# A change to a kernel

A Trainium2 kernel in raw Bass. Each change is traced through the code before it is run; then its result is given, and at the end why.

## The inputs

From the reference program:

~~~python
kernel_name = 'mk_decoder_postln_d1_seqx_r8_56c187'
~~~

The reference program's inputs, by name, type and shape:

~~~text
x: float32 [16, 128, 128]
ctx_1024: float32 [16, 128, 128]
L0_attn_W_Q: float32 [16, 64, 128]
L0_attn_b_Q: float32 [16, 64]
L0_attn_W_K: float32 [16, 64, 128]
L0_attn_b_K: float32 [16, 64]
L0_attn_W_V: float32 [16, 64, 128]
L0_attn_b_V: float32 [16, 64]
L0_attn_W_O: float32 [16, 128, 64]
L0_attn_b_O: float32 [128]
L0_xattn_Wq: float32 [1024, 128]
L0_xattn_bq: float32 [1024]
L0_xattn_Wk: float32 [1024, 128]
L0_xattn_bk: float32 [1024]
L0_xattn_Wv: float32 [1024, 128]
L0_xattn_bv: float32 [1024]
L0_xattn_Wo: float32 [128, 1024]
L0_xattn_bo: float32 [128]
L0_ffn_routing_token: float32 [128]
L0_ffn_light_gamma: float32 [128]
L0_ffn_light_w1: float32 [128, 64]
L0_ffn_light_b1: float32 [64]
L0_ffn_light_w2: float32 [64, 128]
L0_ffn_light_b2: float32 [128]
L0_ffn_heavy_gamma: float32 [128]
L0_ffn_heavy_w1: float32 [128, 512]
L0_ffn_heavy_b1: float32 [512]
L0_ffn_heavy_w2: float32 [512, 128]
L0_ffn_heavy_b2: float32 [128]
~~~

## The kernel

This version passes the check below. Parts that the changes do not touch are left out, as marked.

~~~python
from contextlib import ExitStack
import concourse.bass as bass
from concourse import mybir
B, T, D = 16, 128, 128
H, DH = 16, 64
HD = H * DH
NC = HD // 128
HALF = T // 2
IH, J, K = 2, 4, 8
FH, FL = 512, 64
NF = FH // 128 + 1
GB = 4
BANK = 512
EPS = 1e-5
NG = B // GB
def build(nc, x_nat, x_t, ctx_t, w_qk, w_v, w_o, b_qk, b_v, b_o,
          w2_q, w2_k, w2_v, w2_o, b2_q, b2_k, b2_v, b2_o,
          w_up, g_light, g_heavy, w_down, w_down_light, b_up, bd_light, bd_heavy,
          ident_in, perm_in, mask_in, own_j_in, out):
    fp32 = mybir.dt.float32
    fp32r = mybir.dt.float32r
    ALU = mybir.AluOpType
    ACT = mybir.ActivationFunctionType
    AX = mybir.AxisListType
    ctx = ExitStack()
    with ctx:
        def sb(name, shape, dtype=fp32):
            return ctx.enter_context(nc.sbuf_tensor(name, shape, dtype))
        def sem(name):
            return ctx.enter_context(nc.semaphore(name))
        wqk_hi, wqk_lo = (sb("wqk_" + part, [128, 2 * HD], fp32r) for part in ("hi", "lo"))
        wv_hi, wv_lo = (sb("wv_" + part, [128, HD], fp32r) for part in ("hi", "lo"))
        wk2_hi, wk2_lo = (sb("wk2_" + part, [128, HD], fp32r) for part in ("hi", "lo"))
        wv2_hi, wv2_lo = (sb("wv2_" + part, [128, HD], fp32r) for part in ("hi", "lo"))
        wo = sb("wo", [128, NC * D])
        wq2 = sb("wq2", [128, HD])
        wo2 = sb("wo2", [128, K * D])
        wup = sb("wup", [128, FH + FL])
        wdn = sb("wdn", [128, (NF - 1) * D])
        wdl = sb("wdl", [FL, D])
        bqk = sb("bqk", [128, 2 * NC])
        bv = sb("bv", [128, NC])
        bo_row = sb("bo_row", [128, D])
        bq2 = sb("bq2", [128, NC])
        bk2 = sb("bk2", [128, NC])
        bv2_row = sb("bv2_row", [128, HD])
        bo2_row = sb("bo2_row", [128, D])
# ... lines 48 to 56 left out
        eps = sb("eps", [128, 4])
        xg, xg_hi, xg_lo = sb("xg", [128, GB * T]), sb("xg_hi", [128, GB * T], fp32r), sb("xg_lo", [128, GB * T], fp32r)
        cg, cg_hi, cg_lo = sb("cg", [128, GB * T]), sb("cg_hi", [128, GB * T], fp32r), sb("cg_lo", [128, GB * T], fp32r)
        xres = [sb(f"xres{i}", [T, D]) for i in range(2)]
        qt = sb("qt", [128, NC * GB * T])
        kt = sb("kt", [128, NC * GB * T])
        v = [sb(f"v{i}", [T, HD]) for i in range(2)]
        p = sb("p", [T, H * T])
# ... lines 65 to 67 left out
        pt = sb("pt", [T, H * T])
        ot = sb("ot", [128, NC * T])
        t1 = sb("t1", [T, D])
        st1 = sb("st1", [T, 6])
# ... lines 72 to 79 left out
        v2s = sb("v2s", [T, HD])
        v2 = sb("v2", [128, J * 2 * IH * DH])
        s2 = sb("s2", [128, IH * K * H])
        p2 = sb("p2", [128, IH * K * H])
# ... lines 84 to 93 left out
        x2 = sb("x2", [T, D])
# ... lines 95 to 103 left out
        st3 = sb("st3", [T, GB * 6])
        mv3 = sb("mv3", [T, GB * 2])
        ve3 = sb("ve3", [T, GB])
        rs3 = sb("rs3", [T, GB])
        wqk, wv, wk2, wv2 = pt, p, ot, v2
        ps = ctx.enter_context(nc.psum_tensor("ps", [128, 8 * BANK], fp32))
        def bank(n, cols=BANK, banks=1):
            return ps[:, n * BANK:n * BANK + (banks - 1) * BANK + cols]
        T_BANK = [7, 0, 1, 6]
        V_BANK = [7, 0]
        PV_BANK = [1, 6]
        S_BANK = [7, 0, 1, 6]
        V2, O, PT2, X1T, PV2, Q2, O2, S2 = [2, 3], 4, 5, 2, [3, 4], [5, 2], 3, 4
        BLOCK_BANKS = {"A": [3, 4, 5, 2], "B": [2, 3, 4, 5], "C": [2, 3, 4, 5], "D": [2, 3, 4, 5],
                       "E": [2, 3, 4, 5], "F": [2, 3, 4, 5]}
        def dve_count(group, blk, r):
            return 8 * group + 2 * "ABCD".index(blk) + r + 1
        def k2_dve_count(group, blk, r):
            return 4 * group + 2 * "EF".index(blk) + r + 1
        def k2_act_count(group, blk, r):
            return 4 * group + 2 * "EF".index(blk) + r - 1
        def k2_half(c, h2, ih, src):
            return (kb[64 * ih:64 * ih + 64, :].rearrange("p (b t e g) -> p b t e g", b=GB, e=2, g=H)[:, :, :, ih, 2 * c + h2],
                    src.rearrange("p (b e t) -> p b e t", b=GB, e=2)[64 * h2:64 * h2 + 64, :, ih, :])
        def ot2_half(ih):
            return (ot2[:].rearrange("p (k h e) -> p k h e", k=K, h=H)[:, :, :, ih * J:(ih + 1) * J].rearrange("p k h j -> p j k h"),
                    bank(PV2[ih]).rearrange("p (j k h) -> p j k h", j=J, k=K))
        def act_count(group, blk, r):
            return 8 * group + 2 * "ABCD".index(blk) + r - 1
        H_BANK, X2T_BANK, Y_BANK = [0, 1], 6, 7
        in_xres = [sem(f"in_xres{i}") for i in range(2)]
# ... lines 135 to 154 left out
        x_hi, x_lo, c_hi, c_lo, w_hi, w_lo = (sem(n) for n in ("x_hi", "x_lo", "c_hi", "c_lo", "w_hi", "w_lo"))
        mm_qk, mm_v, mm_s, mm_t, mm_pv, mm_o = (sem(n) for n in ("mm_qk", "mm_v", "mm_s", "mm_t", "mm_pv", "mm_o"))
        mm_x1t, mm_k2, mm_q2, mm_v2, mm_s2 = (sem(n) for n in ("mm_x1t", "mm_k2", "mm_q2", "mm_v2", "mm_s2"))
        mm_pt2, mm_pv2, mm_o2, mm_x2t = (sem(n) for n in ("mm_pt2", "mm_pv2", "mm_o2", "mm_x2t"))
# ... lines 159 to 169 left out
        sum2x_ready, stats2_ready, mv2_ready, ve2_ready, rs2_ready = (
            sem(n) for n in ("sum2x_ready", "stats2_ready", "mv2_ready", "ve2_ready", "rs2_ready"))
        x2_ready, ss_ready, ssm_ready, rn_ready, xn_ready, xnt_ready, x2b_ready = (
            sem(n) for n in ("x2_ready", "ss_ready", "ssm_ready", "rn_ready", "xn_ready", "xnt_ready", "x2b_ready"))
        own_picked, zeroed, half_set, bq_scaled, wup_scaled, bd_summed = (sem(n) for n in ("own_picked", "zeroed", "half_set", "bq_scaled", "wup_scaled", "bd_summed"))
        ht_ready, y_read, stats3_ready, mv3_ready, ve3_ready, rs3_ready, out_ready = (
            sem(n) for n in ("ht_ready", "y_read", "stats3_ready", "mv3_ready", "ve3_ready", "rs3_ready", "out_ready"))
        block = ctx.enter_context(nc.Block())
        FIRST_LOOPED, LAST_LOOPED, LAST = 3, 14, B + 1
        def run_steps(eng, step):
            for s in range(FIRST_LOOPED):
                step(s, s // 2, s // GB, s % GB, s < B, 1 <= s <= B, s >= 2)
            with eng.Fori(0, (LAST_LOOPED + 1 - FIRST_LOOPED) // GB) as i:
                for n in range(FIRST_LOOPED, FIRST_LOOPED + GB):
                    step(GB * i + n, GB // 2 * i + n // 2, i + n // GB, n % GB, True, True, True)
            for s in range(LAST_LOOPED + 1, LAST):
                step(s, s // 2, s // GB, s % GB, s < B, 1 <= s <= B, s >= 2)
        SPLITS = ([(wqk, wqk_hi, wqk_lo, u, in_wqk[u]) for u in range(4)] + [(wv, wv_hi, wv_lo, u, in_wv) for u in range(2)] +
# ... lines 188 to 190 left out
        def _(sp):
# ... lines 192 to 196 left out
            for tile, src, s_in in ((wk2[:], w2_k, in_wk2), (bk2[:], b2_k, in_bqk2), (bq2[:], b2_q, in_bqk2),
# ... lines 198 to 200 left out
                sp.dma_start(tile, src).then_inc(s_in, 16)
            def step(s, h, g, phase, a, bc, d):
                b_par = 1 - phase % 2
                if phase == 3 and not isinstance(s, int):
                    sp.wait_ge(x_lo, g + 1)
                    sp.dma_start(xg[:], x_t[bass.ds(g + 1, 1)].rearrange("g p t -> p (g t)")).then_inc(in_xg, 16)
                    sp.wait_ge(c_lo, g + 1)
                    sp.dma_start(cg[:], ctx_t[bass.ds(g + 1, 1)].rearrange("g p t -> p (g t)")).then_inc(in_cg, 16)
                if a and bc and not (isinstance(s, int) and s == B - 1):
                    sp.wait_ge(sum1_ready, s)
                    sp.dma_start(xres[b_par][:], x_nat[bass.ds(s + 1, 1)].rearrange("b p t -> p (b t)")).then_inc(in_xres[b_par], 16)
                if bc:
                    if d:
                        sp.wait_ge(mm_pv2, 2 * s - 2)
                    else:
                        sp.wait_ge(v2s_ready, 2 * s)
                    for pp in range(2):
                        for j in range(J):
                            for ih in range(IH):
                                first = (ih * K * 2 + pp) * J + j
                                col = ((pp * J + j) * IH + ih) * DH
                                sp.dma_start(v2[:, col:col + DH],
                                             v2s[first:first + (K - 1) * 2 * J + 1:2 * J, :].rearrange("k (g d) -> k g d", g=H)
                                             ).then_inc(v2_moved, 16)
# ... lines 225 to 232 left out
        def _(pool):
# ... lines 234 to 250 left out
            def softmax2(s):
                pool.wait_ge(mx2_ready, s - 1)
                nc.gpsimd.tensor_tensor(s2v, s2v, mx2[:].unsqueeze(2).to_broadcast([128, IH * K, H]),
                                        ALU.subtract).then_inc(sub2_ready, 1)
                pool.wait_ge(inv2_ready, s - 1)
                nc.gpsimd.tensor_tensor(p2[:].rearrange("p (e k g) -> p k e g", e=IH, k=K),
                                        s2[:].rearrange("p (k e g) -> p k e g", k=K, e=IH),
                                        inv2[:].rearrange("p (k e) -> p k e", k=K).unsqueeze(3).to_broadcast([128, K, IH, H]),
                                        ALU.mult).then_inc(p2_ready, 1)
            def rstd2(s):
                pool.wait_ge(mv2_ready, s - 1)
                nc.gpsimd.tensor_tensor(ve2[:], mv2[:, 1:2], eps[:, 0:1], ALU.add).then_inc(ve2_ready, 1)
                pool.wait_ge(ve2_ready, s - 1)
                nc.gpsimd.tensor_tensor(rs2[:], ve2[:], minus_half[:, 0:1], ALU.pow).then_inc(rs2_ready, 1)
            def rms2(s):
                pool.wait_ge(ssm_ready, s - 1)
                nc.gpsimd.tensor_tensor(rn[:], ssm[:], minus_half[:, 0:1], ALU.pow).then_inc(rn_ready, 1)
                nc.gpsimd.tensor_tensor(x2b[:, bass.ds((s - 2) * D, D)], x2[:], bdl_row[:], ALU.add).then_inc(x2b_ready, 1)
            def step(s, h, g, phase, a, bc, d):
                par, b_par = phase % 2, 1 - phase % 2
                if a:
                    pool.wait_ge(in_xres[par], 16 * (h + 1))
                    nc.gpsimd.tensor_tensor(xres[par][:], xres[par][:], bo_row[:], ALU.add).then_inc(xres_ready, 1)
                if d:
                    softmax2(s)
                if bc:
                    pool.wait_ge(mv1_ready, s)
                    nc.gpsimd.tensor_tensor(ve1[:], mv1[:, 1:2], eps[:, 0:1], ALU.add).then_inc(ve1_ready, 1)
# ... lines 279 to 301 left out
                nc.gpsimd.tensor_tensor(rs3[:], ve3[:], minus_half[:], ALU.pow).then_inc(rs3_ready, 1)
        @block.scalar
        def _(act):
            act.dma_start(bqk[:], b_qk).then_inc(in_bqk, 16)
            act.dma_start(xres[0][:], x_nat[0]).then_inc(in_xres[0], 16)
            def split_hi(n):
                tile, hi, _, u, loaded = SPLITS[n]
                act.wait_ge(loaded, 16)
                nc.scalar.activation(hi[:, u * BANK:(u + 1) * BANK], tile[:, u * BANK:(u + 1) * BANK], ACT.Copy).then_inc(w_hi, 1)
            def x_high(group):
                act.wait_ge(in_xg, 16 * group + 16)
                nc.scalar.activation(xg_hi[:], xg[:], ACT.Copy).then_inc(x_hi, 1)
            def c_high(group):
                act.wait_ge(in_cg, 16 * group + 16)
                nc.scalar.activation(cg_hi[:], cg[:], ACT.Copy).then_inc(c_hi, 1)
            def qk_out(group, blk):
                for r in (2, 3):
                    u = 4 * "ABCD".index(blk) + r
                    dst = (qt if u < NC else kt)[:, (u % NC) * GB * T:(u % NC + 1) * GB * T]
                    act.wait_ge(mm_qk, 16 * group + u + 1)
                    nc.scalar.activation(dst, bank(BLOCK_BANKS[blk][r]), ACT.Identity, bias=bqk[:, u:u + 1],
                                         scale=DH ** -0.5 if u < NC else 1.0).then_inc(qk_by_act, 1)
            def k2_out(group, blk):
                for r in (2, 3):
                    c = 4 * "EF".index(blk) + r
                    act.wait_ge(mm_k2, 8 * group + c + 1)
                    for h2 in range(2):
                        for ih in range(IH):
                            dst, src = k2_half(c, h2, ih, bank(BLOCK_BANKS[blk][r]))
                            last = nc.scalar.activation(dst, src, ACT.Identity, bias=bk2[64 * h2:64 * h2 + 64, c:c + 1])
                    last.then_inc(k2_by_act, 1)
            def exp2(s):
                act.wait_ge(sub2_ready, s - 1)
                nc.scalar.activation(s2[:], s2[:], ACT.Exp, scale=DH ** -0.5).then_inc(exp2_ready, 1)
            def regrouped(s):
                act.wait_ge(mm_pv2, 2 * (s - 2) + 1)
                dst, src = ot2_half(0)
                nc.scalar.activation(dst, src, ACT.Copy).then_inc(ot2_by_act, 1)
            def normed_x2(s):
                act.wait_ge(rn_ready, s - 1)
                nc.scalar.activation(xn[:], x2[:], ACT.Copy, scale=rn[:, 0:1]).then_inc(xn_ready, 1)
            def x2_transposed(s, where):
                act.wait_ge(mm_x2t, s - 1)
                nc.scalar.activation(xnt[:, bass.ds((s - 2) * T, T)], bank(where, T), ACT.Copy).then_inc(xnt_ready, 1)
            def step(s, h, g, phase, a, bc, d):
                par, b_par = phase % 2, 1 - phase % 2
                def transposed(u):
                    act.wait_ge(mm_t, 4 * s - 4 + u + 1)
                    nc.scalar.activation(pt[:, u * BANK:(u + 1) * BANK], bank(T_BANK[u]), ACT.Copy).then_inc(pt_ready, 1)
                def exponentials(q):
                    act.wait_ge(max_ready, 4 * s + q + 1)
                    for pos in range(4):
                        hd = 8 * (q // 2) + 2 * pos + q % 2
                        last = nc.scalar.activation(p[:, hd * T:(hd + 1) * T], bank(S_BANK[q])[:, pos * T:(pos + 1) * T], ACT.Exp,
                                                    bias=neg_max[:, hd:hd + 1], accum_out=row_sum[:, hd:hd + 1])
                    last.then_inc(exp_ready, 1)
                static = isinstance(s, int)
                if static and s == 0:
                    x_high(0)
                    split_hi(0)
                    split_hi(1)
                    split_hi(2)
                    act.wait_ge(bq_scaled, 1)
                    qk_out(0, "A")
                    split_hi(3)
                    qk_out(0, "B")
                    split_hi(4)
                    split_hi(5)
                if bc:
                    transposed(0)
                    transposed(1)
                if phase == 0 and a:
                    qk_out(g, "C")
                if bc:
                    transposed(2)
                    transposed(3)
                if d:
                    exp2(s)
                if phase == 0 and a:
                    qk_out(g, "D")
                if phase == 1 and a:
                    k2_out(g, "F")
                if a:
                    for u in range(2):
                        act.wait_ge(mm_v, 2 * s + u + 1)
                        nc.scalar.activation(v[par][:, u * BANK:(u + 1) * BANK], bank(V_BANK[u]), ACT.Copy).then_inc(v_ready, 1)
                if static and s == 0:
                    c_high(0)
                    split_hi(6)
                    split_hi(7)
                if not static or s > 2:
                    normed_x2(s - 1)
                    x2_transposed(s - 1, V_BANK[0])
                if a:
                    exponentials(0)
                if phase == 0 and bc and a:
                    act.wait_ge(mm_v2, 2 * s)
                    c_high(g)
                if bc:
                    act.wait_ge(mm_x1t, s)
                    nc.scalar.activation(x1t[:], bank(X1T, T), ACT.Copy).then_inc(x1t_ready, 1)
                if a:
                    exponentials(1)
                if phase == 3 and not static:
                    act.wait_ge(mm_v, 2 * s + 2)
                    x_high(g + 1)
                if d:
                    regrouped(s)
                if a:
                    exponentials(2)
                    exponentials(3)
                if phase == 3 and not static:
                    qk_out(g + 1, "A")
                if static and s == 0:
                    split_hi(8)
                    split_hi(9)
                if phase == 3 and not static:
                    qk_out(g + 1, "B")
                if phase == 0 and a:
                    if static and s == 0:
# ... lines 422 to 426 left out
            for g in range(B // GB):
                for c in range(NF):
# ... lines 429 to 437 left out
                    if (g, c) == (2, 4):
                        x2_transposed(LAST, X2T_BANK)
                    m = 128 if c < NF - 1 else FL
                    act.wait_ge(mm_h, NF * g + c + 1)
                    nc.scalar.activation(ht[c][0:m, :], bank(H_BANK[(NF * g + c) % 2])[0:m, :], ACT.Gelu,
                                         bias=bup[0:m, c:c + 1]).then_inc(ht_ready, 1)
        @block.vector
        def _(dve):
            dve.wait_ge(in_bqk, 16)
            nc.vector.tensor_scalar(bqk[:, 0:NC], bqk[:, 0:NC], DH ** -0.5, None, ALU.mult).then_inc(bq_scaled, 1)
            dve.wait_ge(bq_scaled, 1)
            s2v = s2[:].rearrange("p (i g) -> p i g", g=H)
            def split_lo(n):
                tile, hi, lo, u, _ = SPLITS[n]
                cols = slice(u * BANK, (u + 1) * BANK)
                dve.wait_ge(w_hi, n + 1)
                nc.vector.tensor_tensor(lo[:, cols], tile[:, cols], hi[:, cols].bitcast(fp32), ALU.subtract).then_inc(w_lo, 1)
            def x_low(group):
                dve.wait_ge(x_hi, group + 1)
                nc.vector.tensor_tensor(xg_lo[:], xg[:], xg_hi[:].bitcast(fp32), ALU.subtract).then_inc(x_lo, 1)
            def c_low(group):
                dve.wait_ge(c_hi, group + 1)
                nc.vector.tensor_tensor(cg_lo[:], cg[:], cg_hi[:].bitcast(fp32), ALU.subtract).then_inc(c_lo, 1)
            def qk_out(group, blk):
                for r in (0, 1):
                    u = 4 * "ABCD".index(blk) + r
                    dst = (qt if u < NC else kt)[:, (u % NC) * GB * T:(u % NC + 1) * GB * T]
                    dve.wait_ge(mm_qk, 16 * group + u + 1)
                    nc.vector.tensor_scalar(dst, bank(BLOCK_BANKS[blk][r]), DH ** -0.5 if u < NC else 1.0, bqk[:, u:u + 1],
                                            ALU.mult, ALU.add).then_inc(qk_by_dve, 1)
            def k2_out(group, blk):
                for r in (0, 1):
                    c = 4 * "EF".index(blk) + r
                    dve.wait_ge(mm_k2, 8 * group + c + 1)
                    for h2 in range(2):
                        for ih in range(IH):
                            dst, src = k2_half(c, h2, ih, bank(BLOCK_BANKS[blk][r]))
                            last = nc.vector.tensor_scalar(dst, src, bk2[64 * h2:64 * h2 + 64, c:c + 1], None, ALU.add)
                    last.then_inc(k2_by_dve, 1)
            def regrouped(s):
                dve.wait_ge(mm_pv2, 2 * (s - 2) + 2)
                dst, src = ot2_half(1)
                nc.vector.tensor_copy(dst, src).then_inc(ot2_by_dve, 1)
            def max2(s):
                dve.wait_ge(s2_ready, s - 1)
                nc.vector.reduce_max(mx2[:], s2v, AX.X).then_inc(mx2_ready, 1)
            def sums2(s):
                dve.wait_ge(exp2_ready, s - 1)
                nc.vector.reduce_sum(sum2[:], s2v, AX.X).then_inc(sum2_ready, 1)
                dve.wait_ge(sum2_ready, s - 1)
                nc.vector.reciprocal(inv2[:], sum2[:]).then_inc(inv2_ready, 1)
            def block_diagonal(s, ih):
                dve.wait_ge(mm_pt2, s - 1)
                o = pb[:, ih * 1024:(ih + 1) * 1024].rearrange("p (q k h) -> p q k h", q=2 * J, k=K)
                i = bank(PT2)[:, ih * 128:(ih + 1) * 128].rearrange("p (q h) -> p q h", h=H)
                nc.vector.tensor_tensor(o, i.unsqueeze(2).to_broadcast([128, 2 * J, K, H]),
                                        mask[:].unsqueeze(1).unsqueeze(3).to_broadcast([128, 2 * J, K, H]),
                                        ALU.mult).then_inc(pb_ready, 1)
            def stats2(s, par):
                dve.wait_ge(mm_o2, s - 1)
                dve.wait_ge(x1b_ready, s - 1)
                nc.vector.tensor_tensor(t2[:], bank(O2, D), x1b[par][:], ALU.add).then_inc(sum2x_ready, 1)
                dve.wait_ge(sum2x_ready, s - 1)
                nc.vector.bn_stats(st2[:], t2[:]).then_inc(stats2_ready, 1)
                dve.wait_ge(bq_scaled, 1)
                dve.wait_ge(stats2_ready, s - 1)
                nc.vector.bn_aggr(mv2[:], st2[:]).then_inc(mv2_ready, 1)
            def x2_out(s):
                dve.wait_ge(rs2_ready, s - 1)
                nc.vector.tensor_scalar(x2[:], t2[:], mv2[:, 0:1], rs2[:, 0:1], ALU.subtract, ALU.mult).then_inc(x2_ready, 1)
                dve.wait_ge(x2_ready, s - 1)
                nc.vector.tensor_tensor_reduce(out=sq[:], in0=x2[:], in1=x2[:], scale=1.0, scalar=0.0,
                                               op0=ALU.mult, op1=ALU.add, accum_out=ss[:, 0:1]).then_inc(ss_ready, 1)
                dve.wait_ge(ss_ready, s - 1)
                nc.vector.tensor_scalar(ssm[:], ss[:], 1e-24, None, ALU.max).then_inc(ssm_ready, 1)
            def step(s, h, g, phase, a, bc, d):
                par, b_par = phase % 2, 1 - phase % 2
                static = isinstance(s, int)
                def q2_out(u):
                    dve.wait_ge(mm_q2, 2 * s - 2 + u + 1)
                    src = bank(Q2[u]).rearrange("p (c e t) -> p c e t", c=4, e=2)
                    for h2 in range(2):
                        rows = slice(64 * h2, 64 * h2 + 64)
                        for ih in range(IH):
                            o = qt2[64 * ih:64 * ih + 64, :].rearrange("p (t h) -> p t h", h=H)[:, :, 8 * u + h2:8 * u + 8:2]
                            last = nc.vector.tensor_tensor(o, src[rows, :, ih, :].rearrange("p c t -> p t c"),
                                                           bq2[rows, 4 * u:4 * u + 4].unsqueeze(1).to_broadcast([64, HALF, 4]), ALU.add)
                    last.then_inc(q2_ready, 1)
                def score_max(q):
                    first = 8 * (q // 2) + q % 2
                    dve.wait_ge(mm_s, 4 * s + q + 1)
                    nc.vector.reduce_max(neg_max[:, first:first + 7:2], bank(S_BANK[q]).rearrange("p (h k) -> p h k", h=4),
                                         AX.X, negate=True).then_inc(max_ready, 1)
                if static and s == 0:
                    x_low(0)
                    split_lo(0)
                    split_lo(1)
                    split_lo(2)
                    qk_out(0, "A")
                    split_lo(3)
                    qk_out(0, "B")
                    split_lo(4)
                    split_lo(5)
                if d:
                    max2(s)
                if phase == 0 and a:
                    qk_out(g, "C")
                if d:
                    sums2(s)
                if phase == 0 and a:
                    qk_out(g, "D")
                if phase == 1 and a:
                    k2_out(g, "F")
                if static and s == 0:
                    c_low(0)
                    split_lo(6)
                    split_lo(7)
                if bc:
                    if static and s == 1:
                        dve.wait_ge(in_bv, 16)
                    for u in range(2):
                        dve.wait_ge(mm_pv, 2 * s - 2 + u + 1)
                        nc.vector.tensor_tensor(ot[:, u * BANK:(u + 1) * BANK].rearrange("p (c t) -> p c t", c=4),
# ... lines 561 to 581 left out
                    block_diagonal(s, 0)
                if a:
                    score_max(0)
                if bc:
                    dve.wait_ge(rs1_ready, s)
                    nc.vector.tensor_scalar(x1[:], t1[:], mv1[:, 0:1], rs1[:, 0:1], ALU.subtract, ALU.mult).then_inc(x1_ready, 1)
                if a:
                    score_max(1)
                if d:
                    block_diagonal(s, 1)
                if a:
                    score_max(2)
                    score_max(3)
                if phase == 3 and not static:
                    x_low(g + 1)
                if phase == 0 and a and bc:
                    c_low(g)
                if bc:
                    if static and s == 1:
                        dve.wait_ge(in_own_j, 16)
                    q2_out(0)
                if d:
                    regrouped(s)
                if a:
                    dve.wait_ge(exp_ready, 4 * s + 2)
                    nc.vector.reciprocal(row_inv[:, 0:8], row_sum[:, 0:8]).then_inc(inv_ready, 1)
                if bc:
                    q2_out(1)
                if phase == 3 and not static:
                    qk_out(g + 1, "A")
                if a:
                    dve.wait_ge(exp_ready, 4 * s + 4)
                    nc.vector.reciprocal(row_inv[:, 8:16], row_sum[:, 8:16]).then_inc(inv_ready, 1)
                if d:
                    stats2(s, par)
                if d:
                    x2_out(s)
                if bc:
                    dve.wait_ge(mm_s2, s)
                    scores = bank(S2, BANK, 2).rearrange("p (k j n) -> p k j n", k=K, j=J)
                    own = s2[:].rearrange("p (k n) -> p k n", k=K)
                    nc.vector.tensor_scalar(own, scores[:, :, 0], own_j[:, 0:1], None, ALU.mult).then_inc(own_picked, 1)
                    for j in range(1, J):
                        dve.wait_ge(own_picked, (J - 1) * s - (J - 1) + j)
                        nc.vector.scalar_tensor_tensor(out=own, in0=scores[:, :, j], scalar=own_j[:, j:j + 1], in1=own,
                                                       op0=ALU.mult, op1=ALU.add).then_inc(own_picked if j < J - 1 else s2_ready, 1)
                if static and s == 0:
                    split_lo(8)
                    split_lo(9)
                    dve.wait_ge(in_bqk2, 32)
                    dve.wait_ge(zeroed, 1)
                if phase == 0 and a:
                    k2_out(g, "E")
                if phase == 3 and not static:
                    qk_out(g + 1, "B")
                if static and s == 1:
                    dve.wait_ge(in_ffn, 8 * 16)
                    nc.vector.tensor_scalar(wup[:, 0:FH], wup[:, 0:FH], gam[:, 1:2], D ** 0.5, ALU.mult, ALU.mult).then_inc(wup_scaled, 1)
                    nc.vector.tensor_scalar(wup[:, FH:FH + FL], wup[:, FH:FH + FL], gam[:, 0:1], D ** 0.5, ALU.mult, ALU.mult).then_inc(wup_scaled, 1)
            run_steps(dve, step)
            def norm3(g):
                t3v = t3.rearrange("p (b d) -> p b d", b=GB)
                dve.wait_ge(x2b_ready, GB * (g + 1))
                dve.wait_ge(mm_y, g + 1)
                if g:
# ... lines 647 to 664 left out
            block_diagonal(LAST, 0)
            block_diagonal(LAST, 1)
            norm3(0)
            regrouped(LAST)
            stats2(LAST, LAST % 2)
            x2_out(LAST)
            norm3(1)
            norm3(2)
            norm3(3)
        @block.tensor
        def _(pe):
            def product3(out_cols, w_hi_cols, w_lo_cols, m_hi, m_lo):
                nc.tensor.matmul(out_cols, w_hi_cols, m_hi, start=True, stop=False)
                nc.tensor.matmul(out_cols, w_hi_cols, m_lo, start=False, stop=False)
                return nc.tensor.matmul(out_cols, w_lo_cols, m_hi, start=False, stop=True)
            def project_qk(group, blk, before):
                for r in range(4):
                    u = 4 * "ABCD".index(blk) + r
                    before(r)
                    cols = slice(u * 128, (u + 1) * 128)
                    product3(bank(BLOCK_BANKS[blk][r]), wqk_hi[:, cols], wqk_lo[:, cols], xg_hi[:], xg_lo[:]).then_inc(mm_qk, 1)
            def project_k2(group, blk, before):
                for r in range(4):
                    c = 4 * "EF".index(blk) + r
                    before(r)
                    cols = slice(c * 128, (c + 1) * 128)
                    product3(bank(BLOCK_BANKS[blk][r]), wk2_hi[:, cols], wk2_lo[:, cols], cg_hi[:], cg_lo[:]).then_inc(mm_k2, 1)
            def transpose_p2(s):
                pe.wait_ge(p2_ready, s - 1)
                for ih in range(IH):
                    last = nc.tensor.transpose(bank(PT2)[:, ih * 128:(ih + 1) * 128], p2[:, ih * 128:(ih + 1) * 128], ident[:])
                last.then_inc(mm_pt2, 1)
            def weighted_v2(s, ih):
                pe.wait_ge(pb_ready, 2 * (s - 2) + ih + 1)
                for n in range(2 * J):
                    j, pp = n // 2, n % 2
                    q = pp * J + j
                    last = nc.tensor.matmul(bank(PV2[ih])[64 * pp:64 * pp + 64, j * 128:(j + 1) * 128],
                                            v2[:, (q * IH + ih) * DH:(q * IH + ih + 1) * DH],
                                            pb[:, (ih * 2 * J + q) * 128:(ih * 2 * J + q + 1) * 128], start=True, stop=True)
                last.then_inc(mm_pv2, 1)
            def project_o2(s):
                pe.wait_ge(ot2_by_act, s - 1)
                pe.wait_ge(ot2_by_dve, s - 1)
                for k in range(K):
                    last = nc.tensor.matmul(bank(O2, D), ot2[:, k * 128:(k + 1) * 128], wo2[:, k * D:(k + 1) * D],
                                            start=k == 0, stop=k == K - 1)
                last.then_inc(mm_o2, 1)
            def transpose_x2(s, where):
                pe.wait_ge(xn_ready, s - 1)
                nc.tensor.transpose(bank(where, T), xn[:], ident[:]).then_inc(mm_x2t, 1)
            def step(s, h, g, phase, a, bc, d):
                par, b_par = phase % 2, 1 - phase % 2
                static = isinstance(s, int)
                late = not static or s > 2
                def read(r, before):
                    group, blk = before
                    if r < 2:
                        pe.wait_ge(qk_by_dve, dve_count(group, blk, r))
                    else:
                        pe.wait_ge(qk_by_act, act_count(group, blk, r))
                def read_k2(r, blk):
                    if r < 2:
                        pe.wait_ge(k2_by_dve, k2_dve_count(g, blk, r))
                    else:
                        pe.wait_ge(k2_by_act, k2_act_count(g, blk, r))
                def ring_wait(r):
                    if phase == 0 and a:
                        read(r, (g, "D"))
                    elif phase == 1 and a:
                        read_k2(r, "F")
                    elif r == 1 and late:
                        pe.wait_ge(sum2x_ready, s - 2)
                    elif r == 2:
                        pe.wait_ge(s2_ready, s - 1)
                def transpose_p(u):
                    if u % 2 == 0:
                        pe.wait_ge(p_ready, 2 * s - 2 + u // 2 + 1)
                    for i in range(4):
                        hd = 4 * u + i
                        last = nc.tensor.transpose(bank(T_BANK[u])[:, i * T:(i + 1) * T], p[:, hd * T:(hd + 1) * T], ident[:])
                    last.then_inc(mm_t, 1)
                if static and s == 0:
                    pe.wait_ge(x_lo, 1)
                    pe.wait_ge(w_lo, WQK_SPLIT[0])
                    project_qk(0, "A", lambda r: None)
                    pe.wait_ge(w_lo, WQK_SPLIT[1])
                    project_qk(0, "B", lambda r: read((r + 3) % 4, (0, "A")))
                    pe.wait_ge(w_lo, WQK_SPLIT[2])
                if static and s == 1:
                    pe.wait_ge(in_ident, 16)
                if bc:
                    transpose_p(0)
                    transpose_p(1)
                if phase == 0 and a:
                    project_qk(g, "C", lambda r: read(r, (g, "B")))
                    if static and s == 0:
                        pe.wait_ge(w_lo, WQK_SPLIT[3])
                if bc:
                    transpose_p(2)
                    transpose_p(3)
                if phase == 0 and a:
                    project_qk(g, "D", lambda r: read(r, (g, "C")))
                if phase == 1 and a:
                    project_k2(g, "F", lambda r: read_k2(r, "E"))
                if a:
                    if static and s == 0:
                        pe.wait_ge(w_lo, WV_SPLIT)
                    if bc:
                        pe.wait_ge(pt_ready, 4 * s - 4 + 2)
                    own = slice(phase * T, (phase + 1) * T)
                    for u in range(2):
                        cols = slice(u * BANK, (u + 1) * BANK)
                        nc.tensor.matmul(bank(V_BANK[u]), xg_lo[:, own], wv_hi[:, cols], start=True, stop=False)
                        nc.tensor.matmul(bank(V_BANK[u]), xg_hi[:, own], wv_hi[:, cols], start=False, stop=False)
                        nc.tensor.matmul(bank(V_BANK[u]), xg_hi[:, own], wv_lo[:, cols], start=False, stop=True).then_inc(mm_v, 1)
                if bc:
                    for u in range(2):
                        pe.wait_ge(pt_ready, 4 * s - 4 + u + 3)
                        if u == 0:
                            pe.wait_ge(v_ready, 2 * s)
                        for i in range(8):
                            hd = 8 * u + i
                            last = nc.tensor.matmul(bank(PV_BANK[u])[64 * (i % 2):64 * (i % 2) + 64, (i // 2) * T:(i // 2 + 1) * T],
                                                    v[b_par][:, hd * DH:(hd + 1) * DH], pt[:, hd * T:(hd + 1) * T], start=True, stop=True)
                        last.then_inc(mm_pv, 1)
                if bc:
                    if static and s == 1:
                        pe.wait_ge(w_lo, WV2_SPLIT)
                    own = slice((phase - 1) % GB * T, ((phase - 1) % GB + 1) * T)
                    for u in range(2):
                        ring_wait(u)
                        cols = slice(u * BANK, (u + 1) * BANK)
                        nc.tensor.matmul(bank(V2[u]), cg_lo[:, own], wv2_hi[:, cols], start=True, stop=False)
                        nc.tensor.matmul(bank(V2[u]), cg_hi[:, own], wv2_hi[:, cols], start=False, stop=False)
                        nc.tensor.matmul(bank(V2[u]), cg_hi[:, own], wv2_lo[:, cols], start=False, stop=True).then_inc(mm_v2, 1)
                    if static and s == 1:
                        pe.wait_ge(in_wo, 16)
# ... lines 803 to 807 left out
                    pe.wait_ge(ot_ready, 2 * s)
                    for c in range(NC):
                        last = nc.tensor.matmul(bank(O, D), ot[:, c * T:(c + 1) * T], wo[:, c * D:(c + 1) * D],
                                                start=c == 0, stop=c == NC - 1)
                    last.then_inc(mm_o, 1)
                if d:
                    ring_wait(3)
                    transpose_p2(s)
                if a and phase == 0:
                    read(1, (g, "D"))
                    read(3, (g, "D"))
                if a:
                    pe.wait_ge(v_ready, 2 * s + 2)
                    if late:
                        pe.wait_ge(xnt_ready, s - 2)
                    for half in range(2):
                        for i in range(8):
                            hd = 8 * half + i
                            rows = slice(64 * (i % 2), 64 * (i % 2) + 64)
                            cols = slice(((hd // 2) * GB + phase) * T, ((hd // 2) * GB + phase + 1) * T)
                            mm = nc.tensor.matmul(bank(S_BANK[2 * half + i % 2])[:, (i // 2) * T:(i // 2 + 1) * T],
                                                  qt[rows, cols], kt[rows, cols], start=True, stop=True)
                            if i >= 6:
                                mm.then_inc(mm_s, 1)
                if bc:
                    if static and s == 1:
                        pe.wait_ge(in_perm, 16)
# ... lines 835 to 837 left out
                def project_q2(u):
                    for c in range(4):
                        last = nc.tensor.matmul(bank(Q2[u])[:, c * T:(c + 1) * T],
                                                wq2[:, (4 * u + c) * 128:(4 * u + c + 1) * 128], x1t[:], start=True, stop=True)
                    last.then_inc(mm_q2, 1)
                if d:
                    pe.wait_ge(v2_moved, 16 * 16 * (s - 1))
                    pe.wait_ge(v2s_ready, 2 * s)
                    weighted_v2(s, 0)
                if bc:
                    if static and s == 1:
                        pe.wait_ge(in_wq2, 16)
# ... lines 850 to 853 left out
                if d:
                    pe.wait_ge(sum1_ready, s)
                    weighted_v2(s, 1)
                if bc:
                    project_q2(1)
                if phase == 3 and not static:
                    pe.wait_ge(x_lo, g + 2)
                    after = [(ot2_by_act, s - 1), (ot2_by_dve, s - 1), (q2_ready, 2 * s - 1), (q2_ready, 2 * s)]
                    project_qk(g + 1, "A", lambda r: pe.wait_ge(*after[r]))
                    read(0, (g + 1, "A"))
                if d:
# ... lines 865 to 882 left out
                    def before_b(r):
                        if r == 0:
                            read(3, (g + 1, "A"))
                        elif r == 1:
                            pe.wait_ge(sum2x_ready, s - 1)
                        else:
                            pe.wait_ge(s2_ready, s)
# ... lines 890 to 894 left out
                    def before_e(r):
                        if static and s == 0:
                            read(r, (0, "D"))
                        elif r == 1:
                            pe.wait_ge(sum2x_ready, s - 1)
                        elif r >= 2:
                            pe.wait_ge(s2_ready, s)
                    project_k2(g, "E", before_e)
            run_steps(pe, step)
            def up(g, c):
                m = 128 if c < NF - 1 else FL
                nc.tensor.matmul(bank(H_BANK[(NF * g + c) % 2])[0:m, :], wup[:, c * 128:c * 128 + m],
                                 xnt[:, g * (GB * T):(g + 1) * (GB * T)], start=True, stop=True).then_inc(mm_h, 1)
            def down(g, c):
                m = 128 if c < NF - 1 else FL
                pe.wait_ge(ht_ready, NF * g + c + 1)
                if c == 0 and g:
                    pe.wait_ge(y_read, g)
                for bb in range(GB):
                    w = wdn[:, c * D:(c + 1) * D] if c < NF - 1 else wdl[:]
                    last = nc.tensor.matmul(bank(Y_BANK)[:, bb * D:(bb + 1) * D], ht[c][0:m, bb * T:(bb + 1) * T], w,
                                            start=c == 0 and bb == 0, stop=c == NF - 1, skip_group_check=True)
                return last
# ... lines 918 to 939 left out
def kernel(x, ctx_1024, L0_attn_W_Q, L0_attn_b_Q, L0_attn_W_K, L0_attn_b_K, L0_attn_W_V, L0_attn_b_V, L0_attn_W_O,
# ... lines 941 to 946 left out
    def a(z):
        return np.ascontiguousarray(np.asarray(z))
    def chunks(z):
        return a(np.asarray(z).reshape(-1, 128).T)
# ... lines 951 to 994 left out
    args = {n: nc.dram_tensor(n, z.shape, mybir.dt.from_np(z.dtype), kind="ExternalInput").ap() for n, z in arrays.items()}
    out = nc.dram_tensor("out", (B, T, D), mybir.dt.float32, kind="ExternalOutput").ap()
# ... lines 997 to 1000 left out
~~~

## The check

Each version is built for the chip and then run in the instruction-level simulator with its race detector on. The run must end, and the outputs must be finite and agree with the reference within bounds. A version can fail by a data race, a semaphore race, a deadlock, NaN or inf, wrong values, a read of memory that it has not written, or a refusal by the build. The simulator fills memory that was never written with NaN and refuses most reads of bytes that still belong to an earlier tile. The race detector takes semaphore waits and drains, with what follows from them, as order. Queue order serves between TensorE's matmuls and transposes, except in the row-tile case below; on another engine it does not order a compute instruction's write after an earlier compute instruction's read, whatever the distance. It also counts as data races, when nothing orders them, two engines on one PSUM bank and 32-partition quadrant, reads included; two matmuls from different row tiles of one tiling mode into one bank and quadrant; and two Pool instructions in which different Q7 cores both read or both write the same 16 partitions, the cores being counted from each operand's start partition. A wait on an engine's compute instruction covers its earlier compute instructions. Most reads of SBUF or PSUM bytes last written under another tensor's name are refused, padding included.

## Change 1, to the kernel above

~~~diff
--- before.py
+++ after.py
@@ -116,6 +116,7 @@
         V2, O, PT2, X1T, PV2, Q2, O2, S2 = [2, 3], 4, 5, 2, [3, 4], [5, 2], 3, 4
         BLOCK_BANKS = {"A": [3, 4, 5, 2], "B": [2, 3, 4, 5], "C": [2, 3, 4, 5], "D": [2, 3, 4, 5],
                        "E": [2, 3, 4, 5], "F": [2, 3, 4, 5]}
+        FIRST_BANKS = S_BANK
         def dve_count(group, blk, r):
             return 8 * group + 2 * "ABCD".index(blk) + r + 1
         def k2_dve_count(group, blk, r):
@@ -314,12 +315,13 @@
             def c_high(group):
                 act.wait_ge(in_cg, 16 * group + 16)
                 nc.scalar.activation(cg_hi[:], cg[:], ACT.Copy).then_inc(c_hi, 1)
-            def qk_out(group, blk):
+            def qk_out(group, blk, banks=None):
+                banks = banks or BLOCK_BANKS[blk]
                 for r in (2, 3):
                     u = 4 * "ABCD".index(blk) + r
                     dst = (qt if u < NC else kt)[:, (u % NC) * GB * T:(u % NC + 1) * GB * T]
                     act.wait_ge(mm_qk, 16 * group + u + 1)
-                    nc.scalar.activation(dst, bank(BLOCK_BANKS[blk][r]), ACT.Identity, bias=bqk[:, u:u + 1],
+                    nc.scalar.activation(dst, bank(banks[r]), ACT.Identity, bias=bqk[:, u:u + 1],
                                          scale=DH ** -0.5 if u < NC else 1.0).then_inc(qk_by_act, 1)
             def k2_out(group, blk):
                 for r in (2, 3):
@@ -362,16 +364,17 @@
                     split_hi(1)
                     split_hi(2)
                     act.wait_ge(bq_scaled, 1)
-                    qk_out(0, "A")
+                    qk_out(0, "A", FIRST_BANKS)
                     split_hi(3)
                     qk_out(0, "B")
-                    split_hi(4)
-                    split_hi(5)
                 if bc:
                     transposed(0)
                     transposed(1)
                 if phase == 0 and a:
                     qk_out(g, "C")
+                if static and s == 0:
+                    split_hi(4)
+                    split_hi(5)
                 if bc:
                     transposed(2)
                     transposed(3)
@@ -458,12 +461,13 @@
             def c_low(group):
                 dve.wait_ge(c_hi, group + 1)
                 nc.vector.tensor_tensor(cg_lo[:], cg[:], cg_hi[:].bitcast(fp32), ALU.subtract).then_inc(c_lo, 1)
-            def qk_out(group, blk):
+            def qk_out(group, blk, banks=None):
+                banks = banks or BLOCK_BANKS[blk]
                 for r in (0, 1):
                     u = 4 * "ABCD".index(blk) + r
                     dst = (qt if u < NC else kt)[:, (u % NC) * GB * T:(u % NC + 1) * GB * T]
                     dve.wait_ge(mm_qk, 16 * group + u + 1)
-                    nc.vector.tensor_scalar(dst, bank(BLOCK_BANKS[blk][r]), DH ** -0.5 if u < NC else 1.0, bqk[:, u:u + 1],
+                    nc.vector.tensor_scalar(dst, bank(banks[r]), DH ** -0.5 if u < NC else 1.0, bqk[:, u:u + 1],
                                             ALU.mult, ALU.add).then_inc(qk_by_dve, 1)
             def k2_out(group, blk):
                 for r in (0, 1):
@@ -503,6 +507,9 @@
                 dve.wait_ge(stats2_ready, s - 1)
                 nc.vector.bn_aggr(mv2[:], st2[:]).then_inc(mv2_ready, 1)
             def x2_out(s):
+                if not (isinstance(s, int) and s == 2):
+                    dve.wait_ge(x2b_ready, s - 2)
+                    dve.wait_ge(xn_ready, s - 2)
                 dve.wait_ge(rs2_ready, s - 1)
                 nc.vector.tensor_scalar(x2[:], t2[:], mv2[:, 0:1], rs2[:, 0:1], ALU.subtract, ALU.mult).then_inc(x2_ready, 1)
                 dve.wait_ge(x2_ready, s - 1)
@@ -533,15 +540,16 @@
                     split_lo(0)
                     split_lo(1)
                     split_lo(2)
-                    qk_out(0, "A")
+                    qk_out(0, "A", FIRST_BANKS)
                     split_lo(3)
                     qk_out(0, "B")
-                    split_lo(4)
-                    split_lo(5)
                 if d:
                     max2(s)
                 if phase == 0 and a:
                     qk_out(g, "C")
+                if static and s == 0:
+                    split_lo(4)
+                    split_lo(5)
                 if d:
                     sums2(s)
                 if phase == 0 and a:
@@ -594,8 +602,6 @@
                     score_max(3)
                 if phase == 3 and not static:
                     x_low(g + 1)
-                if phase == 0 and a and bc:
-                    c_low(g)
                 if bc:
                     if static and s == 1:
                         dve.wait_ge(in_own_j, 16)
@@ -607,6 +613,8 @@
                     nc.vector.reciprocal(row_inv[:, 0:8], row_sum[:, 0:8]).then_inc(inv_ready, 1)
                 if bc:
                     q2_out(1)
+                if phase == 0 and a and bc:
+                    c_low(g)
                 if phase == 3 and not static:
                     qk_out(g + 1, "A")
                 if a:
@@ -614,8 +622,6 @@
                     nc.vector.reciprocal(row_inv[:, 8:16], row_sum[:, 8:16]).then_inc(inv_ready, 1)
                 if d:
                     stats2(s, par)
-                if d:
-                    x2_out(s)
                 if bc:
                     dve.wait_ge(mm_s2, s)
                     scores = bank(S2, BANK, 2).rearrange("p (k j n) -> p k j n", k=K, j=J)
@@ -625,6 +631,8 @@
                         dve.wait_ge(own_picked, (J - 1) * s - (J - 1) + j)
                         nc.vector.scalar_tensor_tensor(out=own, in0=scores[:, :, j], scalar=own_j[:, j:j + 1], in1=own,
                                                        op0=ALU.mult, op1=ALU.add).then_inc(own_picked if j < J - 1 else s2_ready, 1)
+                if d:
+                    x2_out(s)
                 if static and s == 0:
                     split_lo(8)
                     split_lo(9)
@@ -677,12 +685,12 @@
                 nc.tensor.matmul(out_cols, w_hi_cols, m_hi, start=True, stop=False)
                 nc.tensor.matmul(out_cols, w_hi_cols, m_lo, start=False, stop=False)
                 return nc.tensor.matmul(out_cols, w_lo_cols, m_hi, start=False, stop=True)
-            def project_qk(group, blk, before):
+            def project_qk(group, blk, before, banks=None):
                 for r in range(4):
                     u = 4 * "ABCD".index(blk) + r
                     before(r)
                     cols = slice(u * 128, (u + 1) * 128)
-                    product3(bank(BLOCK_BANKS[blk][r]), wqk_hi[:, cols], wqk_lo[:, cols], xg_hi[:], xg_lo[:]).then_inc(mm_qk, 1)
+                    product3(bank((banks or BLOCK_BANKS[blk])[r]), wqk_hi[:, cols], wqk_lo[:, cols], xg_hi[:], xg_lo[:]).then_inc(mm_qk, 1)
             def project_k2(group, blk, before):
                 for r in range(4):
                     c = 4 * "EF".index(blk) + r
@@ -747,9 +755,9 @@
                 if static and s == 0:
                     pe.wait_ge(x_lo, 1)
                     pe.wait_ge(w_lo, WQK_SPLIT[0])
-                    project_qk(0, "A", lambda r: None)
+                    project_qk(0, "A", lambda r: None, FIRST_BANKS)
                     pe.wait_ge(w_lo, WQK_SPLIT[1])
-                    project_qk(0, "B", lambda r: read((r + 3) % 4, (0, "A")))
+                    project_qk(0, "B", lambda r: None)
                     pe.wait_ge(w_lo, WQK_SPLIT[2])
                 if static and s == 1:
                     pe.wait_ge(in_ident, 16)
~~~

### Trace

1. Hunks in order:
 - `FIRST_BANKS = S_BANK`: banks [7, 0, 1, 6].
 - ACT `qk_out` takes `banks`.
 - ACT step 0: block A reads from `FIRST_BANKS`; `split_hi(4)` and `split_hi(5)` move behind `qk_out(g, "C")`.
 - DVE `qk_out` takes `banks`.
 - `x2_out` gains waits on `x2b_ready` and `xn_ready` at s - 2, except at static s = 2.
 - DVE step 0: block A from `FIRST_BANKS`; `split_lo(4)` and `split_lo(5)` move behind C.
 - `c_low(g)` moves from before `q2_out(0)` to after `q2_out(1)`.
 - `x2_out(s)` moves behind the chain that ends in `s2_ready`.
 - PE `project_qk` takes `banks`; at step 0 A uses `FIRST_BANKS` and B loses its `read` of A.

2. Bank agreement for block A. PE r = 0..3 writes banks 7, 0, 1, 6. DVE r = 0, 1 reads 7 and 0 after `mm_qk` 1 and 2; ACT r = 2, 3 reads 1 and 6 after 3 and 4. Every later A call passes no banks on all three engines, so [3, 4, 5, 2] stays consistent there. PSUM sources with fp32 SBUF destinations are legal for both readers.

3. Does B need the lost waits? B writes banks 2, 3, 4, 5 while A's readers are on 7, 0, 1, 6. The sets are disjoint and nothing touched 2..5 earlier. The Trainium skill puts the collision unit at bank and quadrant, so no pair collides. Each of B's products also opens with `start=True`.

4. Who now orders A's reads before banks 7, 0, 1, 6 are reused? C calls `read(r, (g, "B"))`: r = 0 waits `qk_by_dve` >= 8*0 + 2*1 + 0 + 1 = 3, r = 1 waits 4, r = 2 waits `qk_by_act` >= 2 + 2 - 1 = 3, r = 3 waits 4. A's own reads raised each count to 2, so 3 covers them. The first reuse is V at step 0 (banks 7, 0), issued on PE behind C and D; scores and transposes come later still. C's reuse of banks 2..5 waits on B's readers by the same four counts. Closed.

5. Splits 4 and 5 behind C: can PE starve? `SPLITS` opens with four wqk entries, then two wv entries, so 4 and 5 are wv. PE order is A, B, C, a wait on `WQK_SPLIT[3]`, D, then `WV_SPLIT` before V. DVE does splits 0 to 2, A, split 3, B, C, splits 4 and 5, D. For wqk's four quarters split 3 is enough, and it sits before B's output. C therefore finishes, ACT and DVE reach splits 4 and 5, then drain D, and PE's V wait can be met. `split_lo(4)` waits `w_hi` 5, which ACT gives after its own C output, before D. No cycle. The numeric constants are left out, but even a fourth value of 5 or 6 would be met before D, because those splits wait only on C.

6. wv aliases `p`. Does `exponentials` at step 0 overwrite it before split 5 has read it? `exponentials(0)` waits `max_ready` from DVE's `score_max(0)`, later on DVE than `split_lo(5)`; a wait covers earlier instructions. ACT's own reads of `p` in `split_hi` raised `w_hi`, which DVE waited on before that. Ordered.

7. `c_low(g)` at s = 4, 8, 12. It waits `c_hi` >= g + 1 from ACT's `c_high(g)`, which follows `mm_v2` 2s; the old `cg_lo` readers are covered. New predecessors on DVE are `q2_out(0)`, `regrouped`, a reciprocal and `q2_out(1)`. They need `mm_q2` up to 2s, `mm_pv2` and `exp_ready` 4s + 2. PE issues those products ahead of block E; ACT's `c_high` precedes `regrouped` and `exponentials(2)`. Neither printed path needs `c_lo` first.

8. Does PE reach `project_k2(g, "E")` with `cg_lo` complete? Earlier, `q2_ready` 2s also covered `c_low`; now it does not. `before_e` at r = 0 gives no wait on a nonstatic s, and r = 1 only `sum2x_ready`, too late for bank 2's product. An explicit `c_lo` wait would stand in lines left out directly before `before_e`; this cannot be confirmed. SP's `c_lo` wait shows that the semaphore exists, and the semaphore is incremented per group. On printed lines no failure can be drawn, but this is the point of least certainty.

9. `x2_out` behind the scores: a cycle? It used to precede `dve.wait_ge(mm_s2, s)`. `normed_x2(s - 1)` and `x2_transposed(s - 1, ...)` belong to the next step, so for s = 3 they consume `x2_out(2)` from step 2. The score products need q2 and k2 outputs, which come before `x2_out` in both orders or from earlier steps. Pool's `rms2(s)` waits `ssm_ready` longer, but the scores chain uses only `s2`, `own_j` and banks 4 and 5.

10. Waits that `x2_out` carried ahead of the `s2` writes: `rs2_ready`, `x2_ready`, `ss_ready`. Pool's last read of `s2` is the `p2` product; `p2_ready` leads PE's transpose, then `mm_pt2`, and `block_diagonal(s, 0)` waits on it earlier on DVE. DVE's own `sums2` read was closed by its `sum2_ready` wait. The `s2` overwrite stays ordered.

11. The new waits. `rms2(s)` raises `x2b_ready` to s - 1, so `rms2(s - 1)` gives s - 2; `normed_x2(s - 1)` likewise gives `xn_ready` s - 2. At s = 2 there is no earlier x2 and the wait is skipped; s = 3 needs 1, given by `normed_x2(2)` in step 3 ahead of `exponentials(0)`; s = 9 needs 7; s = 16 needs 14; LAST = 17 needs 15. In steps, PE's `xnt_ready` s - 2 wait already precedes o2, so `xn_ready` s - 2 is met before `mm_o2` releases `stats2`. For LAST the ACT tail lines are left out, yet x2's overwrite must already have followed those two reads in a passing kernel, so the wait asks for nothing later.

12. Write-after-read on DVE: `mv2` and `t2` in `x2_out(s)` are read before `x2_ready`, which DVE waits on, so the next `bn_aggr` and t2 write are ordered. `ssm` and `ss` are rewritten only after `x2b_ready`, which follows Pool's `ssm_ready` wait. Pool's next `rs2` write waits `mv2_ready` from a DVE instruction behind `x2_out(s)`.

13. Weighing: the banks close on printed lines; the split order and the x2 move close too, apart from the left-out lines named in steps 5 and 11. The riskiest new access is block E's read of `cg_lo` after `c_low` moved behind `q2_ready`, resting on a `c_lo` wait not printed. For the bank change the closing line is C's `read(r, (g, "B"))`. The forecast is a pass, with a data race on `cg_lo` as the main alternative.

Verdict before the run: it passes the check (chance of passing: 86 in 100).

### Result

The version passed the check.

## Why change 1 passed

A near version failed with a data race:

~~~text
RaceCondition: Single-core race (core 0)
WRITE(x2) without proper synchronization with prior op READ(x2) which is Pool instruction #41, but this WRITE is only synchronized with Pool instructions through #39.
Prior Instruction I-367 :  PL TensorTensor out=[dt.float32@x2b_set:[[2048, 128], [1, 128]]] in=[dt.float32@x2_set:[[128, 128], [1, 128]], dt.float32@bdl_row_set:[[128, 128], [1, 128]]] op=AluOpType.add  update:S[x2b_ready]++1
[cut]
~~~

From that version to this one:

~~~diff
--- before.py
+++ after.py
@@ -623,6 +623,4 @@
                 if d:
                     stats2(s, par)
-                if d:
-                    x2_out(s)
                 if bc:
                     dve.wait_ge(mm_s2, s)
~~~

The move is easiest to break at `x2`. `x2_out` overwrites it while Pool's `rms2` reads it for `x2b` and ACT's `normed_x2` reads it for `xn`. By the code, one `x2_out(s)` runs per step, so the only earlier readers belong to step s - 1. `rms2(s - 1)` brings `x2b_ready` to s - 2 and `normed_x2(s - 1)` brings `xn_ready` to s - 2, which are exactly the values in `dve.wait_ge(x2b_ready, s - 2)` and `dve.wait_ge(xn_ready, s - 2)`. For s = 3 both are 1.

The near version kept the old `x2_out(s)` after `stats2(s, par)` as well as the new one. The first call raises `ssm_ready`, which releases `rms2(s)`. The second call writes `x2` again, but its waits cover only step s - 1's readers; covering this step's add would take `x2b_ready` s - 1. At s = 2 the waits are skipped altogether.

The message fits: the unordered reader is Pool's `x2b` add, #41, and the write is ordered through #39. Since `rms2` issues two instructions, `rn` and then `x2b`, #39 is likely the `rs2` power (`ALU.pow`) behind `rs2_ready`. The rule, from the check, is that a compute instruction's write needs a wait or a drain, or what follows from them, to order it after another engine's earlier read. Deleting the old call leaves one write per step.

On a chip. No chip run of this version is shown, and a pass in the simulator leaves that open.

The trace in hindsight. The forecast was right. Step 11 decided the `x2` question: the waits at s - 2 match one call per step. Step 13 instead ranked `cg_lo` as the riskiest place; the near version failed on `x2`.

Step 11 is false in "In steps, PE's `xnt_ready` s - 2 wait already precedes o2": the printed wait stands under `if a`, and at s = 16 `a` is `s < B`, 16 < 16, so it is not issued there. ACT still issues `normed_x2(15)` in that step, so the new wait is met.

Step 8 rested on left-out lines for an order of `c_low` before block E. The pass shows that the checker found it ordered, though not by which line. Step 5's split constants are also unprinted.

To carry over. When a block that overwrites a shared buffer is moved, check that the old call is gone, and that the counts its waits ask for cover every reader released since the previous write, including those of the same step.
